# A change to a kernel

A Trainium2 kernel in Tile. Each change is traced through the code before it is run; then its result is given, and at the end why.

## The inputs

From the reference program:

~~~python
kernel_name = 'mk_seq_postln_d4_jaxref_r8_66d21c'
~~~

The reference program's inputs, by name, type and shape:

~~~text
L0_attn_tokens: float32 [8, 256, 128]
L0_attn_norm_w: float32 [128]
L0_attn_a: float32 [16, 64, 64]
L0_attn_b: float32 [16, 8, 64]
L0_attn_c: float32 [16, 64, 8]
L0_attn_skip: float32 [16, 8]
L0_attn_w_out: float32 [128, 128]
L0_attn_b_out: float32 [128]
L0_ffn_router_w: float32 [8, 128]
L0_ffn_w1: float32 [8, 128, 256]
L0_ffn_w2: float32 [8, 256, 128]
L1_attn_latent_queries: float32 [1, 64, 16, 8]
L1_attn_W_k: float32 [128, 128]
L1_attn_W_v: float32 [128, 128]
L1_attn_W_g: float32 [1024, 128]
L1_attn_W_p: float32 [128, 128]
L1_ffn_gate_w: float32 [64, 128]
L1_ffn_gate_bias: float32 [64]
L1_ffn_eg_w: float32 [64, 64, 128]
L1_ffn_eu_w: float32 [64, 64, 128]
L1_ffn_ed_w: float32 [64, 128, 64]
L1_ffn_sg_w: float32 [128, 128]
L1_ffn_su_w: float32 [128, 128]
L1_ffn_sd_w: float32 [128, 128]
L2_attn_Wq: float32 [128, 128]
L2_attn_Wk: float32 [128, 128]
L2_attn_Wv: float32 [128, 256]
L2_attn_Wg: float32 [128, 256]
L2_attn_Wgk: float32 [128, 4]
L2_attn_bgk: float32 [4]
L2_attn_Wo: float32 [256, 128]
L2_attn_gnorm_w: float32 [64]
L2_ffn_router_w: float32 [160, 128]
L2_ffn_expert_bias: float32 [160]
L2_ffn_w_gate: float32 [160, 64, 128]
L2_ffn_w_down: float32 [160, 128, 64]
L2_ffn_w_gate_shared: float32 [64, 128]
L2_ffn_w_down_shared: float32 [128, 64]
L3_attn_ln1_w: float32 [6, 128]
L3_attn_ln1_b: float32 [6, 128]
L3_attn_wq: float32 [6, 128, 128]
L3_attn_wk: float32 [6, 128, 128]
L3_attn_wv: float32 [6, 128, 128]
L3_attn_wo: float32 [6, 128, 128]
L3_attn_bo: float32 [6, 128]
L3_attn_ln2_w: float32 [6, 128]
L3_attn_ln2_b: float32 [6, 128]
L3_attn_w1: float32 [6, 128, 512]
L3_attn_w2: float32 [6, 512, 128]
L3_ffn_router_prob: float32 [4, 256, 4]
L3_ffn_norm_w: float32 [128]
L3_ffn_norm_b: float32 [128]
L3_ffn_q_w: float32 [128, 128]
L3_ffn_q_b: float32 [128]
L3_ffn_k_w: float32 [128, 128]
L3_ffn_k_b: float32 [128]
L3_ffn_v_w: float32 [128, 128]
L3_ffn_v_b: float32 [128]
L3_ffn_o_w: float32 [128, 128]
L3_ffn_o_b: float32 [128]
~~~

## The kernel

This version passes the check below. Parts that the changes do not touch are left out, as marked.

~~~python
from contextlib import ExitStack
import numpy as np
import concourse.bass as bass
import concourse.tile as tile
from concourse import mybir
from concourse.masks import make_identity
from concourse._compat import with_exitstack
F32 = mybir.dt.float32
I32 = mybir.dt.int32
U32 = mybir.dt.uint32
AF = mybir.ActivationFunctionType
ALU = mybir.AluOpType
AX = mybir.AxisListType
P = 128
B, T, D = 8, 256, 128
NT = B * T
NG = 4
GT = NT // NG
HT = NT // 2
TILE, BLOCK = 64, 8
NEG = -1.0e30
class Lane:
    def __init__(self, tc, ctx, i):
        self.i = i
        self.small = ctx.enter_context(tc.tile_pool(name=f"small{i}", bufs=3))
        self.x = ctx.enter_context(tc.tile_pool(name=f"x{i}", bufs=2))
        self.ps = ctx.enter_context(tc.tile_pool(name=f"ps_{i}", bufs=2, space=bass.MemoryType.PSUM))
        self.work = None
@with_exitstack
def tile_post_ln_blocks(ctx: ExitStack, tc: tile.TileContext, I, out: bass.AP):
    nc = tc.nc
    V, S, G, PE = nc.vector, nc.scalar, nc.gpsimd, nc.tensor
    const = ctx.enter_context(tc.tile_pool(name="const", bufs=1))
    xtp = ctx.enter_context(tc.tile_pool(name="xtp", bufs=4))
    lanes = [Lane(tc, ctx, i) for i in range(2)]
    dram = ctx.enter_context(tc.tile_pool(name="dram", bufs=1, space=bass.MemoryType.DRAM))
    def bank(pool):
        return pool.tile([P, 512], F32, tag=pool.name, name=pool.name)
    def quarters(t):
        return t.rearrange("p (a b) -> p a b", b=P)
    def load(pool, key, tag=None):
        ap = I[key]
        t = pool.tile(list(ap.shape), F32, tag=tag or key, name=tag or key)
        nc.sync.dma_start(out=t, in_=ap)
        return t
    def load_row(pool, key):
        n = I[key].shape[1]
        t = pool.tile([P, n], F32, tag=key, name=key)
        nc.sync.dma_start(out=t, in_=I[key].partition_broadcast(P))
# ... lines 50 to 67 stand in the diff
        for j in range(4):
# ... lines 69 to 75 stand in the diff
    def transpose4(src, pool):
        ps = quarters(bank(pool))
        for j in range(4):
            PE.transpose(ps[:, j, :], src[:, j, :], ident)
        return ps
    x, xT = [None] * NG, [None] * NG
    acc = [None] * NG
    def tokens(ln, src, tag="x"):
        t = ln.x.tile([P, 4, D], F32, tag=tag, name=tag)
        normalize(ln, t, src)
        return t
    def transposed(ln, src, pool, tag, bufs=None):
        t = pool.tile([P, GT], F32, tag=tag, name=tag, bufs=bufs)
# ... lines 89 to 92 left out
        xT[g] = transposed(ln, x[g], xtp, "xT")
# ... lines 94 to 97 left out
        xT[g] = transposed(ln, x[g], ln.x, "xi", 1)
    def l0_attn(x):
        TB = 16
        cols = [slice(32 * c, 32 * c + 32) for c in range(4)]
        low, high = slice(0, 64), slice(64, 128)
        with ExitStack() as es:
            wp = es.enter_context(tc.tile_pool(name="l0w", bufs=1))
            wk = es.enter_context(tc.tile_pool(name="l0k", bufs=2))
# ... lines 106 to 124 left out
            for g in range(NG):
# ... lines 126 to 134 left out
                for h in range(2):
                    i = 2 * g + h
                    src = ps[:, 2 * h : 2 * h + 2, :].rearrange("p a (b u) -> p (a b) u", u=2)
                    for u in range(2):
                        for e in range(2):
                            S.activation(
                                xd[:, :, u, e, i], src[:, :, u], AF.Copy,
                                scale=normd[:, 2 * u + e : 2 * u + e + 1],
                            )
                    V.tensor_scalar(xnT[:, :, :, i], src, normw, None, ALU.mult)
            ps_m = es.enter_context(tc.tile_pool(name="ps_s", bufs=4, space=bass.MemoryType.PSUM))
# ... lines 146 to 203 left out
            for g in range(NG):
                xb = wk.tile([P, 4, D], F32, tag="sq", name="xb")
# ... lines 206 to 220 left out
    def l0_experts(half):
# ... lines 222 to 225 left out
        def down(w, h, g, begin, end):
            PE.matmul(acc[g], lhsT=w, rhs=h, start=begin, stop=end, skip_group_check=True)
        for u in range(units):
            c = u % chunk
            if c == 0:
# ... lines 231 to 233 left out
                wd = mp.tile([P, chunk, P], F32, tag="wd", name="wd")
# ... lines 235 to 239 left out
            for i, g in enumerate(half):
                pu = bank(ps_m)
                PE.matmul(pu, lhsT=wu[:, c, :], rhs=xT[g], start=True, stop=True)
                h = mp.tile([P, GT], F32, tag="h", name="h", bufs=4)
                S.activation(h, pu, AF.Gelu)
                V.tensor_tensor(h, h, bc[:, i * GT : (i + 1) * GT], ALU.mult)
                todo.append((wd[:, c, :], h, g, u == 0, u == units - 1))
                if len(todo) > 2:
                    down(*todo.pop(0))
        while todo:
            down(*todo.pop(0))
    def to_dram(ln, g, comb_d, cg, n):
        ps = bank(ln.ps)
        for j in range(4):
            PE.transpose(ps[:n, j * P : (j + 1) * P], cg[:, j, :], ident)
        ct = ln.route.tile([P, GT], F32, tag="ct", name="ct")[:n]
# ... lines 256 to 274 stand in the diff
            if h == 0:
                PE.matmul(ps[:, 1, :], lhsT=ones[:, :P], rhs=sel[:, 0, :], start=False, stop=True, skip_group_check=True)
            else:
                PE.matmul(ps, lhsT=ones[:, :P], rhs=sums[:, :2, :], start=False, stop=True, skip_group_check=True)
            S.copy(rk[:, 2 * h : 2 * h + 2, :], ps)
        pc = bank(ln.ps)[:, :n]
        PE.matmul(pc, lhsT=ones[:, :P], rhs=sums[:, 2, :], start=True, stop=True)
        cnt = pp.tile([P, 160], F32, tag=f"cnt{g % 2}", name="cnt")[:, :n]
        V.tensor_copy(cnt, pc)
        upto[g], count[g] = rk, cnt
    def plan(half, r):
        n = r.n
# ... lines 287 to 321 stand in the diff
            V.max(out=p8[:, j, :], in_=at[:, j, :])
        p, q, rw = (ln.pick.tile([P, 4, k], U32, tag=f"pl{i}_{k}", name=f"pl{i}") for i in range(3))
        V.tensor_scalar(p, p8[:, :, :k], -1.0, None, ALU.add)
        V.tensor_scalar(rw, p, P - 1, 2, ALU.bitwise_and, ALU.logical_shift_left)
        V.tensor_scalar(q, p, 7, 3, ALU.logical_shift_right, ALU.bitwise_and)
        V.tensor_tensor(rw, rw, q, ALU.bitwise_or)
        V.tensor_scalar(p, p, 0xFFFFFFFF - (TILE * BLOCK - 1), None, ALU.bitwise_and)
        V.tensor_tensor(rw, rw, p, ALU.bitwise_or)
        row[g] = rw
        for j in range(4):
            for c in range(k):
                i = G.indirect_dma_start(
# ... lines 334 to 342 left out
        for j in range(4):
            for c in range(k):
                V.scalar_tensor_tensor(
                    junk, at[:, j, :], p8[:, j, c : c + 1], weight[g][:, j, :], ALU.is_equal, ALU.mult,
                    accum_out=w8[:, j, c : c + 1],
                )
        share[g] = w8
        wg, wu, wd = r.shared
# ... lines 351 to 356 left out
        py = quarters(bank(ln.ps))
        for j in range(4):
            PE.matmul(py[:, j, :], lhsT=h_[:, j * P : (j + 1) * P], rhs=wd, start=True, stop=True)
# ... lines 360 to 362 left out
    def silu2(pool, m, ps, w, src):
        ps = ps[:m]
        PE.matmul(ps, lhsT=w, rhs=src, start=True, stop=True)
        t = pool.tile([P, GT], F32, tag="sh", name="sh", bufs=1)[:m]
        S.activation(t, ps, AF.Tanh, scale=0.5)
        V.scalar_tensor_tensor(t, t, 1.0, ps, ALU.add, ALU.mult)
# ... lines 369 to 378 stand in the diff
                tc.add_manual_dep(
# ... lines 380 to 425 stand in the diff
            got = gp.tile([P, 8, D], F32, tag="got", name="got")
            for c in range(r.k):
                G.indirect_dma_start(
                    got[:, c, :], None, made[g // 2][: r.places, :], bass.IndirectOffsetOnAxis(row[g][:, j, c : c + 1], 0)
                )
# ... lines 431 to 435 left out
        xT[g] = transposed(ln, x[g], ln.x, "xi", 1)
    def top_k(ln, dst, vals, work, n, k):
        m8 = ln.small.tile([P, 8], F32, tag="m8", name="m8")
        w2 = ln.route.tile([P, 168], F32, tag="m_rep", name="m_rep", bufs=2)[:, : n + 8 - k]
        V.max(out=m8, in_=work)
        if k < 8:
            V.memset(m8[:, k:], NEG)
        V.match_replace(out=w2, in_to_replace=m8, in_values=work, imm_value=2.0 * NEG)
# ... lines 444 to 446 left out
        ps = bank(ln.ps)[:, : 4 * n].rearrange("p (a b) -> p a b", b=n)
# ... lines 448 to 451 left out
        return ln.route.tile([P, 56], F32, tag=tag, name=tag)[:, : 4 * n].rearrange("p (a b) -> p a b", b=n)
    def parts(ln, tag, *sizes):
        t = ln.work.tile([P, sum(4 * n for n in sizes)], F32, tag=tag, name=tag)
        at, out = 0, []
        for n in sizes:
            out.append(t[:, at : at + 4 * n].rearrange("p (a b) -> p a b", b=n))
            at += 4 * n
        return out
# ... lines 460 to 468 left out
    def l0_route(ln, g):
        lg, sel, ex = route_tile(ln, 14, "r1"), route_tile(ln, 8, "r2"), route_tile(ln, 8, "r3")
        ps = logits_of(ln, g, router0, 8)
# ... lines 472 to 480 left out
    def l1_route(ln, g):
        sc, ms, sel = parts(ln, "at", 64, 66, 64)
        S.activation(sc, logits_of(ln, g, routed1.router, 64), AF.Sigmoid)
        V.tensor_tensor(sc, sc, bias1.unsqueeze(1).to_broadcast([P, 4, 64]), ALU.add)
        gs = ln.small.tile([P, 4, 12], F32, tag="gs", name="gs")
# ... lines 486 to 503 left out
    def l2_route(ln, g):
        pr, sel, rk = parts(ln, "zb", 160, 160, 160)
# ... lines 506 to 521 left out
    def l1_attn(es):
        H, L = 16, 64
        sc = 1.0 / np.sqrt(8.0)
        wp = es.enter_context(tc.tile_pool(name="a1w", bufs=1))
        for ln in lanes:
            ln.work = es.enter_context(tc.tile_pool(name=f"a1k{ln.i}", bufs=1))
        wkT, wksT, wvT, wgT, wpT, qblk = (
            load(wp, "A1_" + k) for k in ("wk", "wks", "wv", "wg", "wp", "q")
        )
        cos, sin, cmask, bmask = (load(wp, "A1_" + k) for k in ("cos", "sin", "cmask", "bmask"))
        def run(ln, g):
            wk = ln.work
            kT = wk.tile([P, 4, L], F32, tag="kT", name="kT")
# ... lines 535 to 541 stand in the diff
            t = wk.tile([P, 4, L], F32, tag="rope", name="rope")
            for h in range(2):
# ... lines 544 to 550 stand in the diff
                    pv[:, h, :], lhsT=xa[:, 2 * h : 2 * h + 2, :].rearrange("p a b -> p (a b)"), rhs=wvT,
                    start=True, stop=True,
                )
            S.copy(vs, pv[:, :2, :])
            for jj in range(4):
                ps = bank(ln.ps).rearrange("p (j a c) -> p j a c", j=2, c=L)
                for j in range(2):
                    PE.matmul(ps[:, j], lhsT=qblk[:, 2 * jj + j, :], rhs=kT, start=True, stop=True)
                ps = ps.rearrange("p j a c -> p (j a) c")
                s = wk.tile([P, 8, L], F32, tag="s", name="s", bufs=2)
                V.scalar_tensor_tensor(
                    s, ps, sc, cmask.unsqueeze(1).to_broadcast([P, 8, L]), ALU.mult, ALU.add
# ... lines 563 to 569 stand in the diff
                V.reciprocal(z, z)
                V.tensor_tensor(s, s, bc_last(z, L), ALU.mult)
                pt = transpose4(s.rearrange("p (a n) c -> p a (n c)", n=2), ln.ps)
                S.copy(
                    pT[:, :, 2 * jj : 2 * jj + 2, :].rearrange("p b j c -> p j b c"),
                    pt.rearrange("p (j b) c -> p j b c", j=2),
                )
            xb = wk.tile([P, 4, D], F32, tag="xb", name="xb")
            wT = wk.tile([P, GT], F32, tag="wT", name="wT")
            for b in range(2):
                at = wk.tile([P, 8, D], F32, tag="at", name="at")
# ... lines 581 to 586 left out
                for h in range(2):
                    i = 2 * b + h
                    gs = wk.tile([P, H, L], F32, tag="gs", name="gs", bufs=2)
                    m = ln.small.tile([P, H], F32, tag="gm", name="gm")
                    for q in range(2):
                        pg = bank(ln.ps).rearrange("p (h l) -> p h l", l=L)
                        PE.matmul(
                            pg, lhsT=xT[g][:, i * P : (i + 1) * P],
                            rhs=wgT[:, q * 512 : (q + 1) * 512], start=True, stop=True,
                        )
                        mq = m[:, 8 * q : 8 * q + 8]
                        V.tensor_reduce(mq, pg, AX.X, ALU.max)
                        V.tensor_tensor(gs[:, 8 * q : 8 * q + 8, :], pg, bc_last(mq, L), ALU.subtract)
                    S.activation(gs, gs, AF.Exp, scale=sc)
# ... lines 601 to 607 stand in the diff
                        )
                        S.copy(gT[:, 4 * q : 4 * q + 4, h * P : (h + 1) * P], pt)
                pw = bank(ln.ps)[:, :T]
                for j in range(8):
                    PE.matmul(pw, lhsT=at[:, j, :], rhs=gT[:, j, :], start=(j == 0), stop=(j == 7))
                S.copy(wT[:, b * T : (b + 1) * T], pw)
            po = quarters(bank(ln.ps))
            for j in range(4):
                PE.matmul(po[:, j, :], lhsT=wT[:, j * P : (j + 1) * P], rhs=wpT, start=True, stop=True)
            V.tensor_tensor(xb, po, x[g], ALU.add)
            mixed(ln, g, xb)
        return run
    def l2_attn(es):
        H, DK, DV = 4, 32, 64
        wp = es.enter_context(tc.tile_pool(name="a2w", bufs=1))
# ... lines 623 to 629 stand in the diff
            qT = wk.tile([P, GT], F32, tag="qT", name="qT")
            kT = wk.tile([P, GT], F32, tag="kT", name="kT")
            z = small.tile([P, 4, H], F32, tag="z", name="z")
            V.tensor_tensor(
                z, logits_of(ln, g, wgk, H), bgk.unsqueeze(1).to_broadcast([P, 4, H]), ALU.add
            )
            e = small.tile([P, 4, H], F32, tag="e", name="e")
            S.activation(e, z, AF.Abs)
            S.activation(e, e, AF.Exp, scale=-1.0)
            S.activation(e, e, AF.Ln, bias=1.0)
            V.tensor_scalar(z, z, 0.0, None, ALU.min)
# ... lines 641 to 647 stand in the diff
                PE.matmul(pc[:, 2 * b + 1, :], lhsT=tri[:, P:], rhs=z[:, 2 * b, :], start=True, stop=False)
                PE.matmul(pc[:, 2 * b + 1, :], lhsT=tri[:, :P], rhs=z[:, 2 * b + 1, :], start=False, stop=True)
            ncum = small.tile([P, 4, H], F32, tag="ncum", name="ncum")
            V.tensor_scalar(ncum, pc, -1.0, None, ALU.mult)
            for w, t, f in ((wq, qT, DK**-0.5), (wkk, kT, 1.0)):
                ps = bank(ln.ps)
                PE.matmul(ps, lhsT=w, rhs=xT[g], start=True, stop=True)
                S.activation(t, ps, AF.Copy, scale=f)
            vs = wk.tile([P, 4, H * DV], F32, tag="vs", name="vs")
            gw = wk.tile([P, 4, H, DV], F32, tag="gw", name="gw")
            for j in range(4):
# ... lines 659 to 669 stand in the diff
                c0, c1 = b * T, b * T + P
                decs = []
                for h in range(H):
                    pd = bank(ln.ps)
                    PE.matmul(pd[:, :T], lhsT=zb[:, 2 * b, h, :], rhs=tri, start=True, stop=False)
                    PE.matmul(pd[:, P:T], lhsT=zb[:, 2 * b + 1, h, :], rhs=tri[:, :P], start=False, stop=True)
# ... lines 676 to 688 left out
                    decs.append(dec)
                po = bank(ln.ps)
                for h, dec in enumerate(decs):
                    hv = slice(h * DV, (h + 1) * DV)
                    o0, o1 = po[:, h * DV : (h + 1) * DV], po[:, 256 + h * DV : 256 + (h + 1) * DV]
# ... lines 694 to 696 left out
                o = wk.tile([P, 8, DV], F32, tag="o", name="o", bufs=2)
                po = po.rearrange("p (a d) -> p a d", d=DV)
                S.activation(o, po, AF.Square)
                ms = small.tile([P, 8], F32, tag="ms", name="ms")
# ... lines 701 to 709 stand in the diff
            py = quarters(bank(ln.ps))
            for b in range(2):
                for t in range(2):
                    for k in range(2):
                        PE.matmul(
                            py[:, 2 * b + t, :], lhsT=oTs[b][:, 2 * t + k, :], rhs=wo[:, k, :],
                            start=(k == 0), stop=(k == 1),
                        )
            V.tensor_tensor(xb, py, x[g], ALU.add)
            mixed(ln, g, xb)
        return run
    def l3_attn(es):
        H, DH, DEPTH = 8, 16, 6
        wp = es.enter_context(tc.tile_pool(name="a3w", bufs=1))
        ww = es.enter_context(tc.tile_pool(name="a3l", bufs=2))
        for ln in lanes:
            ln.work = es.enter_context(tc.tile_pool(name=f"a3k{ln.i}", bufs=1))
        lnp = {k: load(wp, "A3_" + k) for k in ("ln1_w", "ln1_b", "ln2_w", "ln2_b")}
        hmask = load(wp, "A3_hmask")
        bo = load_row(wp, "A3_bo")
        def normed(ln, src, k, i):
# ... lines 731 to 739 stand in the diff
            wk, small = ln.work, ln.small
            nT = normed(ln, y, "ln1", i)
            qs = wk.tile([P, 4 * H, DH], F32, tag="qs", name="qs")
            vs = wk.tile([P, 4, D], F32, tag="vs", name="vs")
            for hf in range(2):
                ps = bank(ln.ps).rearrange("p (s j d) -> p s j d", s=2, j=2)
                for j in range(2):
                    c = (2 * hf + j) * P
                    PE.matmul(ps[:, :, j, :], lhsT=nT[:, c : c + P], rhs=wqv, start=True, stop=True)
                qp = ps[:, 0, :, :].rearrange("p j (h d) -> p (j h) d", d=DH)
                qh = qs[:, 2 * H * hf : 2 * H * (hf + 1), :]
                m = small.tile([P, 2 * H], F32, tag="qm", name="qm")
                V.tensor_reduce(m, qp, AX.X, ALU.max)
                V.tensor_tensor(qh, qp, bc_last(m, DH), ALU.subtract)
                S.copy(vs[:, 2 * hf : 2 * hf + 2, :], ps[:, 1, :, :])
            S.activation(qs, qs, AF.Exp)
# ... lines 756 to 762 stand in the diff
            nm = small.tile([P, 2], F32, tag="nm", name="nm")
            kz = small.tile([P, 2], F32, tag="kz", name="kz")
            V.tensor_reduce(nm, pk.rearrange("p (b t) -> p b t", b=2), AX.X, ALU.max, negate=True)
            for b in range(2):
                S.activation(
                    ek[:, b, :], pk[:, b * T : (b + 1) * T], AF.Exp, bias=nm[:, b : b + 1],
                    accum_out=kz[:, b : b + 1],
# ... lines 770 to 772 left out
            S.copy(ks, transpose4(ek.rearrange("p b (t c) -> p (b t) c", c=P), ln.ps))
            qT = wk.tile([P, GT], F32, tag="qT", name="qT")
# ... lines 775 to 789 left out
                )
            aT = wk.tile([P, GT], F32, tag="aT", name="aT")
            S.copy(aT, pa)
            po = quarters(bank(ln.ps))
# ... lines 794 to 802 stand in the diff
            for f in range(4):
                ph = bank(ln.ps)
                PE.matmul(ph, lhsT=w1[:, f * P : (f + 1) * P], rhs=nT, start=True, stop=True)
                S.activation(hT[:, f, :], ph, AF.Copy, scale=0.01)
                V.tensor_tensor(hT[:, f, :], ph, hT[:, f, :], ALU.max)
            po = quarters(bank(ln.ps))
            for j in range(4):
                for f in range(4):
                    PE.matmul(
                        po[:, j, :], lhsT=hT[:, f, j * P : (j + 1) * P], rhs=w2[:, f, :],
                        start=(f == 0), stop=(f == 3),
                    )
            y2 = wk.tile([P, 4, D], F32, tag="y2", name="y2")
            V.tensor_tensor(y2, po, y1, ALU.add)
            return y2
        def run(half):
            y = {g: x[g] for g in half}
            for i in range(DEPTH):
                w = [load(ww, f"A3_{k}{i}", tag=k) for k in ("wqv", "wk", "wo", "w1", "w2")]
                for g in half:
                    y[g] = layer(lanes[g % 2], y[g], i, *w)
            for g in half:
                ln = lanes[g % 2]
                xb = ln.work.tile([P, 4, D], F32, tag="zn", name="xb")
# ... lines 827 to 829 left out
    def l3_ffn(es):
        H, DH, SEG = 8, 16, 64
        width = [D >> e for e in range(4)]
        sc = D**-0.5
        wp = es.enter_context(tc.tile_pool(name="f3w", bufs=1))
        wq, wkk, wv, wo, nw, nb, qb, kb = (
# ... lines 836 to 838 left out
        for ln in lanes:
# ... lines 840 to 843 left out
        ob = wp.tile([P, 2, D], F32, tag="ob", name="ob")
        G.memset(ob, 0.0)
        for e in range(4):
            nc.sync.dma_start(
                out=ob[(e % 2) * SEG : (e % 2 + 1) * SEG, e // 2, : width[e]],
                in_=I["F3_ob"][:, : width[e]].partition_broadcast(SEG),
            )
        def run(ln, g, banks):
            wk = ln.work
            turn = [0]
            def score():
                turn[0] += 1
                return bank(banks[turn[0] % len(banks)])
# ... lines 857 to 863 stand in the diff
            for w, bias, t in ((wq, qb, q), (wkk, kb, k)):
                for r in range(2):
                    ps = score().rearrange("p (b e c) -> p b e c", b=2, e=4)
                    for e in range(4):
                        m = width[e]
                        PE.matmul(ps[:, :, e, :], lhsT=w[:m, r, :], rhs=nT[:m, :, e, :], start=True, stop=True)
                    S.activation(
                        t[:, r, :], ps.rearrange("p b e c -> p (b e c)"), AF.Identity, bias=bias[:, r : r + 1]
                    )
            pv = quarters(bank(ln.ps))
# ... lines 874 to 886 left out
            at = wk.tile([P, 4, D], F32, tag="qs", name="at")
            for b in range(2):
# ... lines 889 to 903 left out
                for r in range(2):
# ... lines 905 to 914 left out
                    po = bank(ln.ps)[:, :T]
# ... lines 916 to 934 left out
            xb = wk.tile([P, 4, D], F32, tag="y1", name="xb")
            for t in range(2):
# ... lines 937 to 942 left out
                for s in range(2):
                    m, sp = width[2 * t + s], slice(s * SEG, (s + 1) * SEG)
# ... lines 945 to 950 left out
    first, second = (0, 1), (2, 3)
    def stage(shut, run, route, half, r):
        for g in half:
            ln = lanes[g % 2]
# ... lines 955 to 957 left out
        plan(half, r)
    def gather1(ln, g):
        gather(ln, g, routed1)
    def gather2(ln, g):
        gather(ln, g, routed2)
    with ExitStack() as moe:
        mw = moe.enter_context(tc.tile_pool(name="moe_s", bufs=1, side="right"))
# ... lines 965 to 970 stand in the diff
            xp = es.enter_context(tc.tile_pool(name="x0", bufs=NG))
            for g in range(NG):
                x0.append(xp.tile([P, 4, D], F32, tag="x0", name="x0"))
                nc.sync.dma_start(
                    out=x0[g], in_=I["x"][g * GT : (g + 1) * GT, :].rearrange("(j p) d -> p j d", p=P)
                )
            router0, upper = load(mw, "F0_router"), load(mw, "upper")
# ... lines 978 to 1001 stand in the diff
        with ExitStack():
            for ln in lanes:
                ln.route = rs.enter_context(tc.tile_pool(name=f"route{ln.i}", bufs=1, side="right"))
            es = rs.enter_context(ExitStack())
            with ExitStack() as dense:
                mp = dense.enter_context(tc.tile_pool(name="moe", bufs=2, side="right"))
                for g in range(NG):
                    l0_route(lanes[g % 2], g)
                l0_experts(first)
                run = l1_attn(es)
                stage(close, run, l1_route, first, routed1)
                l0_experts(second)
            sp = moe.enter_context(tc.tile_pool(name="sp", bufs=2, side="right"))
# ... lines 1015 to 1031 left out
    last = l3_ffn(ctx)
# ... lines 1033 to 1035 left out
    more = [ctx.enter_context(tc.tile_pool(name=f"ps_x{i}", bufs=2, space=bass.MemoryType.PSUM)) for i in range(2)]
    for g in second:
        last(lanes[g % 2], g, [lanes[g % 2].ps, more[g % 2]])
def _layout(d):
# ... lines 1040 to 1047 left out
    zb = np.zeros((16, 8, 2, 8, 64), f)
# ... lines 1049 to 1077 left out
    o["A1_q"] = z.reshape(P, 8, P)
    inv = f(1.0) / f(10000.0) ** (np.arange(0, 8, 2, dtype=f) / f(8))
    pos = (128 * np.arange(2)[:, None] + np.arange(64)[None]).astype(f)
    ang = pos[None] * inv[(np.arange(P) % 8) // 2][:, None, None]
    o["A1_cos"] = np.cos(ang).astype(f)
    o["A1_sin"] = (np.sin(ang) * np.where(np.arange(P) % 2, 1, -1)[:, None, None]).astype(f)
    lat = np.arange(P)
    o["A1_cmask"] = np.where(np.arange(64)[None] <= lat[:, None] % 64, 0, NEG).astype(f)
    o["A1_bmask"] = (
        (2 * np.arange(8)[None, :, None] + lat[:, None, None] // 64) == lat[None, None, :] // 8
# ... lines 1088 to 1108 stand in the diff
    o["A2_mask"] = np.where(later, 0, NEG).astype(f)
    for k in ("ln1_w", "ln1_b", "ln2_w", "ln2_b"):
        o["A3_" + k] = a["L3_attn_" + k].T
    o["A3_bo"] = a["L3_attn_bo"].reshape(1, -1)
    o["A3_hmask"] = (lat[:, None] // 16 == lat[None] // 16).astype(f)
    for i in range(6):
        o[f"A3_wqv{i}"] = np.concatenate([a["L3_attn_wq"][i], a["L3_attn_wv"][i]], 1)
        for k in ("wk", "wo", "w1"):
            o[f"A3_{k}{i}"] = a["L3_attn_" + k][i]
        o[f"A3_w2{i}"] = rows_of(a["L3_attn_w2"][i])
    def spread(w):
        z = np.zeros(w.shape[:-1] + (2, 4, 32), w.dtype)
# ... lines 1121 to 1146 left out
~~~

## The check

Each version is built for the chip and then run in the instruction-level simulator with its race detector on. The run must end, and the outputs must be finite and agree with the reference within bounds. A version can fail by a data race, a semaphore race, a deadlock, NaN or inf, wrong values, a read of memory that it has not written, or a refusal by the build. The simulator fills memory that was never written with NaN and refuses most reads of bytes that still belong to an earlier tile. Tile gives a tile its slot at its first write; tiles of one tag take their slots in the order in which the code first writes them, while other ready work may be reordered; a deadlock over slots is found when the kernel is built. The race detector takes semaphore waits and drains, with what follows from them, as order. Queue order serves between TensorE's matmuls and transposes, except in the row-tile case below; on another engine it does not order a compute instruction's write after an earlier compute instruction's read, whatever the distance. It also counts as data races, when nothing orders them, two engines on one PSUM bank and 32-partition quadrant, reads included; two matmuls from different row tiles of one tiling mode into one bank and quadrant; and two Pool instructions in which different Q7 cores both read or both write the same 16 partitions, the cores being counted from each operand's start partition. A wait on an engine's compute instruction covers its earlier compute instructions. Most reads of SBUF or PSUM bytes last written under another tensor's name are refused, padding included.

## Change 1, to the kernel above

~~~diff
--- before.py
+++ after.py
@@ -50,18 +50,29 @@
         return t
     ident = const.tile([P, P], F32, tag="ident", name="ident")
     make_identity(nc, ident)
-    nhalf = const.tile([P, 16], F32, tag="nhalf", name="nhalf")
-    G.memset(nhalf, -0.5)
+    magic = const.tile([P, 16], U32, tag="magic", name="magic")
+    V.memset(magic, 0x5F3759E0)
     ones = const.tile([P, 160], F32, tag="ones", name="ones")
     V.memset(ones, 1.0)
     def bc_last(ap, n):
         return ap.unsqueeze(len(ap.shape)).to_broadcast(list(ap.shape) + [n])
     def inv_sqrt(ln, var, n, eps, scale=1.0):
-        t = ln.small.tile([P, n], F32, tag="rs_t", name="rs_t")
-        r = ln.small.tile([P, n], F32, tag="rs_r", name="rs_r")
-        V.tensor_scalar(t, var, scale, eps, ALU.mult, ALU.add)
-        G.tensor_tensor(out=r, in0=t, in1=nhalf[:, :n], op=ALU.pow)
-        return r
+        def t(tag, dt=F32):
+            return ln.small.tile([P, n], dt, tag=f"{tag}{n}", name=tag)
+        v, i, y, a, b = t("rs_v"), t("rs_i", U32), t("rs_y"), t("rs_a"), t("rs_b")
+        V.tensor_scalar(v, var, scale, eps, ALU.mult, ALU.add)
+        V.tensor_scalar(i, v.bitcast(U32), 1, 0xFFFFFFFF, ALU.logical_shift_right, ALU.bitwise_xor)
+        V.tensor_tensor(i, i, magic[:, :n], ALU.add)
+        g = i.bitcast(F32)
+        V.tensor_tensor(a, g, g, ALU.mult)
+        V.scalar_tensor_tensor(a, a, -1.0, v, ALU.mult, ALU.mult)
+        V.tensor_scalar(b, a, 0.375, 0.875, ALU.mult, ALU.add)
+        V.scalar_tensor_tensor(b, a, 1.0, b, ALU.add, ALU.mult)
+        V.scalar_tensor_tensor(y, b, 1.0, g, ALU.add, ALU.mult)
+        V.tensor_tensor(a, y, y, ALU.mult)
+        V.scalar_tensor_tensor(a, a, -0.5, v, ALU.mult, ALU.mult)
+        V.scalar_tensor_tensor(y, a, 1.5, y, ALU.add, ALU.mult)
+        return y
     def normalize(ln, dst, src, eps=1e-5):
         st = ln.small.tile([P, 4, 6], F32, tag="bn_st", name="bn_st")
         mv = ln.small.tile([P, 4, 2], F32, tag="bn_mv", name="bn_mv")
@@ -69,7 +80,13 @@
             V.bn_stats(st[:, j, :], src[:, j, :])
             V.bn_aggr(mv[:, j, :], st[:, j, :])
         r = inv_sqrt(ln, mv[:, :, 1], 4, eps)
-        for j in range(4):
+        off = ln.small.tile([P, 2], F32, tag="bn_off", name="bn_off")
+        V.scalar_tensor_tensor(off, mv[:, 2:, 0], -1.0, r[:, 2:], ALU.mult, ALU.mult)
+        for j in range(2):
+            S.activation(
+                dst[:, 2 + j, :], src[:, 2 + j, :], AF.Identity, bias=off[:, j : j + 1], scale=r[:, 2 + j : 3 + j]
+            )
+        for j in range(2):
             V.tensor_scalar(
                 dst[:, j, :], src[:, j, :], mv[:, j, 0:1], r[:, j : j + 1], ALU.subtract, ALU.mult
             )
@@ -256,19 +273,20 @@
         S.copy(ct, ps[:n])
         nc.sync.dma_start(out=comb_d[g // 2][:, (g % 2) * GT : (g % 2 + 1) * GT], in_=ct)
     class Routed:
-        def __init__(self, n, k, gated, keys, router, shared):
-            self.n, self.k, self.gated, self.keys = n, k, gated, keys
+        def __init__(self, name, n, k, gated, router, shared):
+            self.name, self.n, self.k, self.gated = name, n, k, gated
             self.router, self.shared = router, shared
-            self.blocks = -(-(HT * k // TILE + n) // BLOCK)
+            self.first = n // BLOCK
+            self.blocks = self.first + HT * k // TILE // BLOCK
             self.places = self.blocks * BLOCK * TILE
     chosen, upto, count, weight = [None] * NG, [None] * NG, [None] * NG, [None] * NG
     row, share = [None] * NG, [None] * NG
     placing, owner = [[], []], [None, None]
     def ranks(ln, g, sel, cg, rk, sums, n):
         chosen[g], weight[g] = sel, cg
-        G.tensor_tensor(out=sums[:, 0, :], in0=sel[:, 0, :], in1=sel[:, 1, :], op=ALU.add)
+        V.tensor_tensor(sums[:, 0, :], sel[:, 0, :], sel[:, 1, :], ALU.add)
         for j in range(2):
-            G.tensor_tensor(out=sums[:, j + 1, :], in0=sums[:, j, :], in1=sel[:, j + 2, :], op=ALU.add)
+            V.tensor_tensor(sums[:, j + 1, :], sums[:, j, :], sel[:, j + 2, :], ALU.add)
         for h in range(2):
             ps = bank(ln.ps)[:, : 2 * n].rearrange("p (a b) -> p a b", b=n)
             PE.matmul(ps, lhsT=upper, rhs=sel[:, 2 * h : 2 * h + 2, :], start=True, stop=False, skip_group_check=True)
@@ -287,35 +305,39 @@
         def t(tag, dt=F32):
             return pp.tile([P, 160], dt, tag=tag, name=tag)[:, :n]
         c0, c1 = (count[g] for g in half)
-        total, whole, size, end, begin, begin1 = t("total"), t("whole", U32), t("size"), t("end"), t("begin"), t("begin1")
-        V.tensor_tensor(total, c0, c1, ALU.add)
-        V.tensor_scalar(whole, total, TILE - 1.0, None, ALU.add)
+        whole, size, end, jump = t("whole", U32), t("size"), t("end"), t("jump")
+        V.tensor_tensor(size, c0, c1, ALU.add)
+        V.tensor_scalar(size, size, TILE - 1.0, TILE - 1.0, ALU.add, ALU.max)
+        V.tensor_copy(whole, size)
         V.tensor_scalar(whole, whole, 0xFFFFFFFF - (TILE - 1), None, ALU.bitwise_and)
-        V.tensor_copy(size, whole)
+        V.tensor_scalar(size, whole, -float(TILE), 0.0, ALU.add, ALU.max)
         V.tensor_tensor_scan(end, ones[:, :n], size, 0.0, ALU.mult, ALU.add)
-        V.tensor_tensor(begin, end, size, ALU.subtract)
-        V.tensor_tensor(begin1, begin, c0, ALU.add)
-        tiles = r.blocks * BLOCK
-        cols = -(-tiles // P)
-        et = pp.tile([P, 3], F32, tag="et", name="et")
-        for c in range(cols):
-            V.scalar_tensor_tensor(
-                total, end, tile_at[:, c : c + 1], ones[:, :n], ALU.is_le, ALU.mult, accum_out=et[:, c : c + 1]
-            )
-        ei = pp.tile([P, 3], I32, tag="ei", name="ei")
-        V.tensor_scalar(ei[:, :cols], et[:, :cols], n - 1.0, None, ALU.min)
+        et = pp.tile([P, 1], F32, tag="et", name="et")
+        own = pp.tile([P, 160], F32, tag="own_c", name="own_c")[:, :n]
+        V.scalar_tensor_tensor(own, end, tile_at, ones[:, :n], ALU.is_le, ALU.mult, accum_out=et)
+        ei = pp.tile([P, 1], I32, tag="ei", name="ei")
+        V.tensor_scalar(ei, et, n - 1.0, None, ALU.min)
         ed = owner_d[half[0] // 2]
-        nc.sync.dma_start(out=ed.rearrange("o (c p) -> p (o c)", p=P)[:, :cols], in_=ei[:, :cols])
-        own = pp.tile([1, 3 * P], I32, tag="own", name="own", bufs=2)
-        nc.sync.dma_start(out=own[:, : cols * P], in_=ed[:, : cols * P])
+        nc.sync.dma_start(out=ed.rearrange("o p -> p o"), in_=ei)
+        own = pp.tile([1, P], I32, tag="own", name="own", bufs=2)
+        nc.sync.dma_start(out=own, in_=ed)
         owner[half[0] // 2] = own
+        V.tensor_tensor(end, end, size, ALU.subtract)
+        V.scalar_tensor_tensor(jump, end, TILE * (n - 1.0), first_at[:, :n], ALU.add, ALU.subtract)
         placing[half[0] // 2] = []
-        for g, b in zip(half, (begin, begin1)):
-            place(lanes[g % 2], g, r, b)
-    def place(ln, g, r, begin):
+        for g, c in zip(half, (None, c0)):
+            place(lanes[g % 2], g, r, c, jump)
+    def place(ln, g, r, before, jump):
         n, k, h = r.n, r.k, g // 2
         at = upto[g]
-        V.tensor_tensor(at, at, begin.unsqueeze(1).to_broadcast([P, 4, n]), ALU.add)
+        if before is not None:
+            V.tensor_tensor(at, at, before.unsqueeze(1).to_broadcast([P, 4, n]), ALU.add)
+        far = parts(ln, r.spare, n)[0]
+        V.scalar_tensor_tensor(
+            far, at, float(TILE), jump.unsqueeze(1).to_broadcast([P, 4, n]), ALU.is_gt, ALU.mult
+        )
+        V.tensor_tensor(at, at, first_at[:, :n].unsqueeze(1).to_broadcast([P, 4, n]), ALU.add)
+        V.tensor_tensor(at, at, far, ALU.add)
         V.tensor_tensor(at, at, chosen[g], ALU.mult)
         p8 = ln.pick.tile([P, 4, 8], F32, tag="p8", name="p8")
         for j in range(4):
@@ -369,10 +391,12 @@
         return t
     def routed_experts(half, r):
         hf = half[0] // 2
-        gk, dk = r.keys
         wide = 2 if r.gated else 1
+        n = wide * TILE
+        numbers = []
         for blk in range(r.blocks):
             rows = slice(blk * BLOCK * TILE, (blk + 1) * BLOCK * TILE)
+            own = blk < r.first
             xb = sp.tile([P, 4, D], F32, tag="xb", name="xb", bufs=3)
             ld = nc.sync.dma_start(out=xb, in_=placed[hf][rows, :].rearrange("(p c) d -> p c d", c=4)).ins
             for i in placing[hf]:
@@ -380,46 +404,73 @@
                     ld, i.name, mybir.DependencyInfo(mybir.DependencyClass.Sync, mybir.DependencyReason.DATA),
                     reason="rows of the block",
                 )
-            wg = sp.tile([P, BLOCK, 2 * TILE], F32, tag="wg", name="wg")[:, :, : wide * TILE]
-            wd = sp.tile([P, BLOCK // 2, D], F32, tag="wd", name="wd")
-            for i in range(BLOCK):
-                e = nc.sync.value_load(
-                    owner[hf][0:1, blk * BLOCK + i : blk * BLOCK + i + 1], min_val=0, max_val=r.n - 1
-                )
-                nc.sync.dma_start(out=wg[:, i, :], in_=I[gk][bass.ds(e, 1), :, :].rearrange("e p n -> p (e n)"))
-                lo = (i % 2) * TILE
-                nc.sync.dma_start(
-                    out=wd[lo : lo + TILE, i // 2, :], in_=I[dk][bass.ds(e, 1), :, :].rearrange("e p n -> p (e n)")
-                )
+            w = sp.tile([P, BLOCK * 3 * TILE], F32, tag="w", name="w")
+            if own:
+                es = slice(blk * BLOCK, (blk + 1) * BLOCK)
+                wg = w[:, : BLOCK * n].rearrange("p (i c) -> p i c", c=n)
+                wd = w[:, BLOCK * n : BLOCK * (n + TILE)].rearrange("p (i c) -> p i c", c=D)
+                nc.sync.dma_start(out=wg, in_=I[r.name + "_wg"][:, es, :])
+                nc.sync.dma_start(out=wd, in_=I[r.name + "_wd"][:, es.start // 2 : es.stop // 2, :])
+            else:
+                wt = w[:, : BLOCK * (n + TILE)].rearrange("p (i c) -> p i c", c=n + TILE)
+                if not numbers:
+                    at = (blk - r.first) * BLOCK
+                    numbers = list(nc.values_load_multi_w_load_instructions(
+                        owner[hf][0:1, at : at + BLOCK], engines=(mybir.EngineType.SP,),
+                        min_val=0, max_val=r.n - 1,
+                        skip_runtime_bounds_check_because="a count of experts, at most the last one",
+                    )[1])
+                for i in range(BLOCK):
+                    e = numbers.pop(0)
+                    nc.sync.dma_start(
+                        out=wt[:, i, :], in_=I[r.name + "_w"][bass.ds(e, 1), :, :].rearrange("e p n -> p (e n)")
+                    )
+                wg, wd = wt[:, :, :n], wt[:, :, n:]
+            xg = sp.tile([P, GT], F32, tag="xg", name="xg")
             pt = transpose4(xb, ps_m)
-            xg = sp.tile([P, GT], F32, tag="xg", name="xg")
-            S.copy(quarters(xg), pt)
-            pg = bank(ps_m).rearrange("p (u a b) -> p u a b", u=2, b=TILE)
+            if r.gated:
+                S.copy(quarters(xg), pt)
+            else:
+                V.tensor_copy(quarters(xg), pt)
+            m = GT // 2 if own else GT
+            h = sp.tile([P, GT], F32, tag="h", name="h")[:, :m]
+            pgs = []
             for u in range(wide):
+                pg = bank(ps_m)[:, :m].rearrange("p (a b) -> p a b", b=TILE)
                 for i in range(BLOCK):
-                    lo = (i % 2) * TILE
-                    PE.matmul(
-                        pg[lo : lo + TILE, u, i // 2, :], lhsT=wg[:, i, u * TILE : (u + 1) * TILE],
-                        rhs=xg[:, i * TILE : (i + 1) * TILE], start=True, stop=True,
-                    )
-            h = sp.tile([P, BLOCK // 2, TILE], F32, tag="h", name="h")
-            S.activation(h, pg[:, 0], AF.Tanh, scale=0.5)
-            V.scalar_tensor_tensor(h, h, 1.0, pg[:, 0], ALU.add, ALU.mult)
+                    for half_ in (i % 2,) if own else range(2):
+                        PE.matmul(
+                            pg[half_ * TILE : (half_ + 1) * TILE, i // 2 if own else i, :],
+                            lhsT=wg[:, i, u * TILE : (u + 1) * TILE],
+                            rhs=xg[:, i * TILE : (i + 1) * TILE], start=True, stop=True,
+                        )
+                pgs.append(pg.rearrange("p a b -> p (a b)"))
+            S.activation(h, pgs[0], AF.Tanh, scale=0.5)
+            V.scalar_tensor_tensor(h, h, 1.0, pgs[0], ALU.add, ALU.mult)
             if r.gated:
-                V.tensor_tensor(h, h, pg[:, 1], ALU.mult)
-            po = quarters(bank(ps_m))
-            for i in range(BLOCK):
-                lo = (i % 2) * TILE
-                PE.matmul(
-                    po[lo : lo + TILE, i // 2, :], lhsT=h[lo : lo + TILE, i // 2, :], rhs=wd[lo : lo + TILE, i // 2, :],
-                    start=True, stop=True,
-                )
+                V.tensor_tensor(h, h, pgs[1], ALU.mult)
+            h = h.rearrange("p (a b) -> p a b", b=TILE)
+            po = [bank(ps_m) for _ in range(1 if own else 2)]
+            for i in range(0, BLOCK, 2):
+                for a in range(2):
+                    for b in range(2):
+                        if own and a != b:
+                            continue
+                        k = slice(a * TILE, (a + 1) * TILE)
+                        out_ = po[0 if own else a]
+                        c, m = i // 2, D if own else TILE
+                        PE.matmul(
+                            out_[b * TILE : (b + 1) * TILE, c * m : (c + 1) * m],
+                            lhsT=h[k, i // 2 if own else i + b, :], rhs=wd[k, i // 2 if own else i + b, :],
+                            start=True, stop=True,
+                        )
             ob = sp.tile([P, 4, D], F32, tag="ob", name="ob")
-            if r.gated:
-                S.copy(ob, po)
+            if own:
+                S.copy(ob, quarters(po[0]))
             else:
-                V.tensor_copy(ob, po)
-            nc.sync.dma_start(out=made[hf][rows, :].rearrange("(p c) d -> p c d", c=4), in_=ob)
+                for a in range(2):
+                    S.copy(ob[:, :, a * TILE : (a + 1) * TILE], po[a][:, : 4 * TILE].rearrange("p (c d) -> p c d", d=TILE))
+            S.dma_start(out=made[hf][rows, :].rearrange("(p c) d -> p c d", c=4), in_=ob)
     def gather(ln, g, r):
         y = x[g]
         for j in range(4):
@@ -535,7 +586,7 @@
             vs = wk.tile([P, 2, D], F32, tag="vs", name="vs")
             pT = wk.tile([P, 2, 8, P], F32, tag="pT", name="pT")
             xa = wk.tile([P, 4, L], F32, tag="xa", name="xa")
-            G.tensor_copy(xa, quarters(xT[g])[:, :, :L])
+            S.copy(xa, quarters(xT[g])[:, :, :L])
             pk, pr = (bank(ln.ps)[:, : 4 * L].rearrange("p (a b) -> p a b", b=L) for _ in range(2))
             PE.matmul(pk, lhsT=wkT, rhs=xa, start=True, stop=True)
             PE.matmul(pr, lhsT=wksT, rhs=xa, start=True, stop=True)
@@ -544,7 +595,7 @@
                 k2 = kT[:, 2 * h : 2 * h + 2, :]
                 V.tensor_tensor(k2, pk[:, 2 * h : 2 * h + 2, :], cos, ALU.mult)
                 V.tensor_tensor(t[:, 2 * h : 2 * h + 2, :], pr[:, 2 * h : 2 * h + 2, :], sin, ALU.mult)
-                G.tensor_tensor(out=k2, in0=k2, in1=t[:, 2 * h : 2 * h + 2, :], op=ALU.add)
+                V.tensor_tensor(k2, k2, t[:, 2 * h : 2 * h + 2, :], ALU.add)
             pv = quarters(bank(ln.ps))
             for h in range(2):
                 PE.matmul(
@@ -563,7 +614,7 @@
                 )
                 m = ln.small.tile([P, 8], F32, tag="m", name="m")
                 V.tensor_reduce(m, s, AX.X, ALU.max)
-                G.tensor_tensor(out=s, in0=s, in1=bc_last(m, L), op=ALU.subtract)
+                V.tensor_tensor(s, s, bc_last(m, L), ALU.subtract)
                 S.activation(s, s, AF.Exp)
                 z = ln.small.tile([P, 8], F32, tag="z", name="z")
                 V.tensor_reduce(z, s, AX.X, ALU.add)
@@ -601,7 +652,7 @@
                     z = ln.small.tile([P, H], F32, tag="gz", name="gz")
                     V.tensor_reduce(z, gs, AX.X, ALU.add)
                     V.reciprocal(z, z)
-                    G.tensor_tensor(out=gs, in0=gs, in1=bc_last(z, L), op=ALU.mult)
+                    V.tensor_tensor(gs, gs, bc_last(z, L), ALU.mult)
                     for q in range(2):
                         pt = transpose4(
                             gs[:, 8 * q : 8 * q + 8, :].rearrange("p (j h) l -> p j (h l)", h=2), ln.ps
@@ -623,7 +674,8 @@
         for ln in lanes:
             ln.work = es.enter_context(tc.tile_pool(name=f"a2k{ln.i}", bufs=1))
         wq, wkk, wvg, wgk, wo = (load(wp, "A2_" + k) for k in ("wq", "wk", "wvg", "wgk", "wo"))
-        bgk, gnorm = load_row(wp, "A2_bgk"), load_row(wp, "A2_gnorm")
+        bgk, gnorm = load_row(wp, "A2_bgk"), load(wp, "A2_gnorm")
+        V.tensor_scalar(wo, wo, gnorm, 0.5, ALU.mult, ALU.mult)
         tri, cmask = load(wp, "A2_tri"), load(wp, "A2_mask")
         def run(ln, g):
             wk, small = ln.work, ln.small
@@ -641,7 +693,7 @@
             V.tensor_tensor(z, z, e, ALU.subtract)
             V.tensor_scalar(z, z, 1.0 / 16.0, None, ALU.mult)
             zb = wk.tile([P, 4, H, P], F32, tag="zb", name="zb")
-            G.tensor_copy(zb, bc_last(z, P))
+            S.copy(zb, bc_last(z, P))
             pc = bank(ln.ps)[:, : 4 * H].rearrange("p (a b) -> p a b", b=H)
             for b in range(2):
                 PE.matmul(pc[:, 2 * b, :], lhsT=tri[:, :P], rhs=z[:, 2 * b, :], start=True, stop=True)
@@ -659,11 +711,9 @@
                 ps = bank(ln.ps)
                 PE.matmul(ps, lhsT=xT[g][:, j * P : (j + 1) * P], rhs=wvg, start=True, stop=True)
                 V.tensor_copy(vs[:, j, :], ps[:, :256])
-                S.activation(gw[:, j, :, :], ps[:, 256:].rearrange("p (h d) -> p h d", d=DV), AF.Silu)
-                G.tensor_tensor(
-                    out=gw[:, j, :, :], in0=gw[:, j, :, :],
-                    in1=gnorm.unsqueeze(1).to_broadcast([P, H, DV]), op=ALU.mult,
-                )
+                pg = ps[:, 256:].rearrange("p (h d) -> p h d", d=DV)
+                S.activation(gw[:, j, :, :], pg, AF.Tanh, scale=0.5)
+                V.scalar_tensor_tensor(gw[:, j, :, :], gw[:, j, :, :], 1.0, pg, ALU.add, ALU.mult)
             xb = wk.tile([P, 4, D], F32, tag="xb", name="xb")
             oTs = []
             for b in range(2):
@@ -701,9 +751,7 @@
                 V.tensor_reduce(ms, o, AX.X, ALU.add)
                 r = inv_sqrt(ln, ms, 8, 1e-5, 1.0 / DV)
                 V.tensor_tensor(o, po, bc_last(r, DV), ALU.mult)
-                G.tensor_tensor(
-                    out=o, in0=o, in1=gw[:, 2 * b : 2 * b + 2, :, :].rearrange("p a h d -> p (a h) d"), op=ALU.mult
-                )
+                V.tensor_tensor(o, o, gw[:, 2 * b : 2 * b + 2, :, :].rearrange("p a h d -> p (a h) d"), ALU.mult)
                 oT = wk.tile([P, 4, P], F32, tag="oT", name="oT", bufs=2)
                 S.copy(oT, transpose4(o.rearrange("p (k h) d -> p k (h d)", h=2), ln.ps))
                 oTs.append(oT)
@@ -731,9 +779,9 @@
             zn = ln.work.tile([P, 4, D], F32, tag="zn", name="zn")
             normalize(ln, zn, src)
             t = ln.work.tile([P, GT], F32, tag="nT", name="nT")
-            V.tensor_scalar(
-                quarters(t), transpose4(zn, ln.ps), lnp[k + "_w"][:, i : i + 1], lnp[k + "_b"][:, i : i + 1],
-                ALU.mult, ALU.add,
+            S.activation(
+                quarters(t), transpose4(zn, ln.ps), AF.Identity,
+                bias=lnp[k + "_b"][:, i : i + 1], scale=lnp[k + "_w"][:, i : i + 1],
             )
             return t
         def layer(ln, y, i, wqv, wkk, wo, w1, w2):
@@ -756,7 +804,7 @@
             z = small.tile([P, 4 * H], F32, tag="qz", name="qz")
             V.tensor_reduce(z, qs, AX.X, ALU.add)
             V.reciprocal(z, z)
-            G.tensor_tensor(out=qs, in0=qs, in1=bc_last(z, DH), op=ALU.mult)
+            V.tensor_tensor(qs, qs, bc_last(z, DH), ALU.mult)
             pk = bank(ln.ps)
             PE.matmul(pk, lhsT=wkk, rhs=nT, start=True, stop=True)
             ek = wk.tile([P, 2, T], F32, tag="ek", name="ek")
@@ -794,9 +842,7 @@
             for j in range(4):
                 PE.matmul(po[:, j, :], lhsT=aT[:, j * P : (j + 1) * P], rhs=wo, start=True, stop=True)
             y1 = wk.tile([P, 4, D], F32, tag="y1", name="y1")
-            G.tensor_tensor(
-                out=y1, in0=y, in1=bo[:, i * D : (i + 1) * D].unsqueeze(1).to_broadcast([P, 4, D]), op=ALU.add
-            )
+            V.tensor_tensor(y1, y, bo[:, i * D : (i + 1) * D].unsqueeze(1).to_broadcast([P, 4, D]), ALU.add)
             V.tensor_tensor(y1, po, y1, ALU.add)
             nT = normed(ln, y1, "ln2", i)
             hT = wk.tile([P, 4, GT], F32, tag="hT", name="hT")
@@ -857,7 +903,7 @@
             zn = wk.tile([P, 4, D], F32, tag="zn", name="zn")
             normalize(ln, zn, x[g])
             nT = wk.tile([P, GT], F32, tag="nT", name="nT")
-            V.tensor_scalar(nT, transpose4(zn, ln.ps).rearrange("p j c -> p (j c)"), nw, nb, ALU.mult, ALU.add)
+            S.activation(quarters(nT), transpose4(zn, ln.ps), AF.Identity, bias=nb, scale=nw)
             nT = nT.rearrange("p (b e c) -> p b e c", b=2, e=4)
             qk = wk.tile([P, 2, 2, GT], F32, tag="hT", name="qk")
             q, k = qk[:, 0], qk[:, 1]
@@ -965,6 +1011,8 @@
         pp = moe.enter_context(tc.tile_pool(name="plan", bufs=1, side="right"))
         for ln in lanes:
             ln.pick = moe.enter_context(tc.tile_pool(name=f"pick{ln.i}", bufs=2, side="right"))
+        first_at = mw.tile([P, 160], F32, tag="first_at", name="first_at")
+        G.iota(first_at, pattern=[[TILE, 160]], base=0, channel_multiplier=0, allow_small_or_imprecise_dtypes=True)
         comb0 = [dram.tile([8, HT], F32, tag=f"comb0{h}", name=f"comb0{h}") for h in range(2)]
         x0 = []
         with ExitStack() as es:
@@ -978,24 +1026,26 @@
             tile_at = load(mw, "tile_at")
             bias1, bias2 = load_row(mw, "F1_gate_bias"), load_row(mw, "F2_bias")
             routed1 = Routed(
-                64, 6, True, ("F1_wg", "F1_wd"), load(mw, "F1_gate_w"),
+                "F1", 64, 6, True, load(mw, "F1_gate_w"),
                 tuple(load(mw, k) for k in ("F1_sg", "F1_su", "F1_sd")),
             )
             routed2 = Routed(
-                160, 8, False, ("F2_wg", "F2_wd"), load(mw, "F2_router"),
+                "F2", 160, 8, False, load(mw, "F2_router"),
                 (load(mw, "F2_sg"), None, load(mw, "F2_sd")),
             )
+            routed1.spare, routed2.spare = "xb", "gw"
             l0_attn(x0)
         places = max(routed1.places, routed2.places)
         placed = [dram.tile([places, D], F32, tag=f"placed{h}", name=f"placed{h}") for h in range(2)]
         made = [dram.tile([places, D], F32, tag=f"made{h}", name=f"made{h}") for h in range(2)]
-        owner_d = [dram.tile([1, 3 * P], I32, tag=f"owner{h}", name=f"owner{h}") for h in range(2)]
-        zero = mw.tile([P, 4 * D], F32, tag="zero", name="zero")
+        owner_d = [dram.tile([1, P], I32, tag=f"owner{h}", name=f"owner{h}") for h in range(2)]
+        zero = mw.tile([P, D], F32, tag="zero", name="zero")
         V.memset(zero, 0.0)
         for h in range(2):
             for b in range(places // (4 * P)):
                 nc.sync.dma_start(
-                    out=placed[h][b * 4 * P : (b + 1) * 4 * P, :].rearrange("(p c) d -> p (c d)", c=4), in_=zero
+                    out=placed[h][b * 4 * P : (b + 1) * 4 * P, :].rearrange("(p c) d -> p c d", c=4),
+                    in_=zero.unsqueeze(1).to_broadcast([P, 4, D]),
                 )
         ps_m = moe.enter_context(tc.tile_pool(name="ps_m", bufs=4, space=bass.MemoryType.PSUM))
         rs = moe
@@ -1088,21 +1138,25 @@
     ).astype(f)
     o["F1_gate_w"] = a["L1_ffn_gate_w"].T
     o["F1_gate_bias"] = a["L1_ffn_gate_bias"].reshape(1, 64)
-    o["F1_wg"] = np.concatenate([a["L1_ffn_eg_w"], a["L1_ffn_eu_w"]], 1).transpose(0, 2, 1)
-    o["F1_wd"] = a["L1_ffn_ed_w"].transpose(0, 2, 1)
+    def tiled(name, gates, down):
+        w = np.concatenate(gates, 1).transpose(0, 2, 1)
+        d = down.transpose(0, 2, 1)
+        o[name + "_wg"] = w.transpose(1, 0, 2)
+        o[name + "_wd"] = d.reshape(-1, P, D).transpose(1, 0, 2)
+        o[name + "_w"] = np.concatenate([w, d.reshape(-1, 64, 2, 64).transpose(0, 2, 1, 3).reshape(-1, P, 64)], 2)
+    tiled("F1", [a["L1_ffn_eg_w"], a["L1_ffn_eu_w"]], a["L1_ffn_ed_w"])
+    tiled("F2", [a["L2_ffn_w_gate"]], a["L2_ffn_w_down"])
     o["F1_sg"], o["F1_su"], o["F1_sd"] = (a[f"L1_ffn_{k}_w"].T for k in ("sg", "su", "sd"))
     o["F2_router"] = a["L2_ffn_router_w"].T
     o["F2_bias"] = a["L2_ffn_expert_bias"].reshape(1, 160)
-    o["F2_wg"] = a["L2_ffn_w_gate"].transpose(0, 2, 1)
-    o["F2_wd"] = a["L2_ffn_w_down"].transpose(0, 2, 1)
     o["F2_sg"] = a["L2_ffn_w_gate_shared"].T
     o["F2_sd"] = a["L2_ffn_w_down_shared"].T
     o["upper"] = np.triu(np.ones((P, P), f))
-    o["tile_at"] = (TILE * np.arange(3 * P, dtype=f)).reshape(3, P).T
+    o["tile_at"] = (TILE * np.arange(P, dtype=f)).reshape(P, 1)
     o["A2_wq"], o["A2_wk"], o["A2_wgk"] = (a["L2_attn_" + k] for k in ("Wq", "Wk", "Wgk"))
     o["A2_wvg"] = np.concatenate([a["L2_attn_Wv"], a["L2_attn_Wg"]], 1)
     o["A2_bgk"] = a["L2_attn_bgk"].reshape(1, 4)
-    o["A2_gnorm"] = a["L2_attn_gnorm_w"].reshape(1, 64)
+    o["A2_gnorm"] = np.tile(a["L2_attn_gnorm_w"], 2).reshape(P, 1)
     o["A2_wo"] = rows_of(a["L2_attn_Wo"])
     later = np.arange(T)[None] >= np.arange(P)[:, None]
     o["A2_tri"] = later.astype(f)
~~~

### Trace

1. Hunks in order.
- Constants: `nhalf` is replaced by U32 `magic`; `inv_sqrt` becomes a bit-trick seed plus two refinements on VectorE, tags `rs_*{n}`.
- `normalize`: quarters 2, 3 move to ScalarE; new tile `off`.
- `Routed`: `first`, new `blocks`; `ranks` adds move from G to V.
- `plan`/`place`: one own tile per expert plus overflow tiles; new `own_c`, `jump`, `far`; `et`, `ei`, `own` shrink.
- `routed_experts`: tag `w`, batched register loads, more `ps_m` banks, store issued from ScalarE.
- l1 hunks: G to S or V.
- l2: `gnorm` and 0.5 folded into `wo`; Silu becomes Tanh form; G to S or V.
- l3: affine steps to ScalarE; G to V.
- Main: `first_at` iota, `spare` tags, `owner_d` `[1, P]`, broadcast `zero`.
- `_layout`: `tiled`, `tile_at` `[P, 1]`, `A2_gnorm` `[P, 1]`.

2. Seed in `inv_sqrt`. Take v = 1.0, bits 0x3F800000. `logical_shift_right` 1 gives 0x1FC00000; `bitwise_xor` 0xFFFFFFFF gives 0xE03FFFFF = 3,762,290,687. Both are bit operations and exact. Next is `V.tensor_tensor(i, i, magic[:, :n], ALU.add)` with magic 0x5F3759E0 = 1,597,463,008. The sum is 5,359,753,695, above 4,294,967,295. The wanted seed 0x3F7759DF (about 0.966) is that sum minus 2^32, so the trick needs a wrapping 32-bit add. Is the overflow general? It occurs whenever `bits >> 1` is below magic. For finite positive v, `bits >> 1` is at most 0x3FBFFFFF, so every element of every call overflows.

3. Does VectorE wrap? The Trainium skill, "VectorE: DVE Perf Modes", states that the engine computes in fp32, converts integer operands, and is exact only below 2^24. The Trainium skill, "GPSIMD Engine Reference", gives the exact wrapping 32-bit add as a property of GpSimd's `TENSOR_TENSOR`. This add sits on V. By the VectorE page the ALU would hold about 5.36e9 in fp32 and would have to write it as U32, out of range. How that conversion ends, the Trainium skill does not say. Rounding alone, 512 units at that size, would be harmless to a seed; the range would be the fault. A clamp yields 0xFFFFFFFF, and `g = i.bitcast(F32)` is then a NaN pattern. `a = g*g`, `b`, `y` all inherit it, and `normalize` multiplies every token by `r`. A conversion that drops the high bit would leave a usable seed.

4. Refinement algebra, given a good g. `a = -g²v`; with e = 1 + a, `b = e(0.375a + 0.875) = e/2 + 3e²/8`; `y = (1 + b)g`; then `y(1.5 - 0.5y²v)`. Both are correct steps. All five tiles are written before being read. Whether left-out lines still name `nhalf` cannot be seen.

5. `normalize`: `off = -mean*r` for quarters 2, 3, so `src*r + off` equals `(src - mean)*r`. `off[:, j]` pairs with `r[:, 2 + j]`. S and V write disjoint quarters of `dst`, and Tile orders same-bank pairs if `src` is PSUM.

6. Counts. routed1: `first` = 8, overflow 1024·6/64/8 = 12, blocks 20; old value ceil(160/8) = 20. routed2: 20 + 16 = 36; old ceil(288/8) = 36. Overflow tiles are 96 and 128, within the 128 entries of `own`; the last load reads `at` = 120..127. Overflow tiles needed, the sum of ceil(c/64) - 1, never exceed 96 or 128.

7. `plan`. c = 0: 63 masks to 0, minus 64, clamps to 0. c = 64: 127 masks to 64, size 0. c = 65: 128, size 64. `et` reads `end` before `end` is overwritten with the begins; Tile orders that pair. `jump = begin + 64(n-1) - 64e`. `upper` includes the diagonal, so ranks start at 1. Rank r ≤ 64 lands at 64e + r; r > 64 lands at 64n + begin + (r - 64), and `-1.0` makes it zero-based. 64n equals `first`·512, the start of the overflow blocks. `first_at` is written by the iota before either use.

8. `far`. It takes tag `xb` (256 of 512 columns) or `gw` (640 of 1024) in `ln.work`, one slot each. `at` lives in tags `wT` and `zb`, so `far` does not wait on its own input. The earlier `xb` ends in `mixed` and `gw` in the `o` multiply, both before `plan`. `far` is written whole before its read. No slot cycle shows.

9. `ps_m`, four slots, overflow gated block: `pt`, `pg`, `pg`, `po[0]`, `po[1]`. The fifth request needs one free slot; `pt` is released by the copy into `xg`, which depends on nothing later. Own blocks take at most four.

10. Row tiles. `pg` matmuls use all 128 rows and write column halves. Own block, i = 0: a = b = 0 writes `po[0][0:64, 0:128]`, a = b = 1 writes `po[0][64:128, 0:128]`; different row tiles meet in one bank but in quadrants 0-1 against 2-3. Overflow block: row tile a writes only `po[a]`, i = 6 ending at column 256, and the copy reads `[:, :256]`, all written.

11. Weights. Own gated: `wg` columns 0..1024, `wd` 1024..1536 as 4×128; ungated 0..512 and 512..1024. `_wd` puts expert 2j + a on partitions 64a upward, matching `h[k, i // 2]`. Overflow: `_w` puts output half a on partitions 64a upward, `h` is computed on both halves, and `ob[:, :, 64a:64a+64]` takes `po[a]`. Tile i + b lands on partition half b, column i//2, as the row mapping expects.

12. DMAs. The `zero` source repeats with step 0; the Trainium skill, "DMA: Bandwidth & Descriptors", allows a repeating source and forbids only a repeated destination, and each `placed` row is named once. The store to `made` from the ScalarE queue is a plain copy into a pool tile that Tile tracks for `gather`. The manual edges on `ld` remain. The multi-register load cannot be judged from the printed lines.

13. l2 gate: `(tanh(x/2) + 1)·x = 2·silu(x)`, cancelled by the 0.5 in `wo`. `oT` has partition h·64 + d, and `np.tile(..., 2)` gives `gnorm[p % 64]`, so the row scaling fits. The other G-to-V and V-to-S moves have fp32 SBUF or single-PSUM operands and keep their arithmetic. SBUF: tag `w` has 1536 columns, as `wg` plus `wd` had; `h` grows 1 KiB per slot while `zero` loses 1.5 KiB.

14. Weighing. Routing, banks and slots close. The U32 add on VectorE overflows on every schedule and at the first `inv_sqrt` call, ahead of all routing code. The likeliest result is an all-ones word read as NaN and spread through the normalised tokens. A wrapping conversion would let the version pass; that is the smaller chance. The forecast is NaN.

Verdict before the run: it produces NaN or inf (chance of passing: 22 in 100).

### Result

The version passed the check. It also gave the right result on a Trainium2 chip.

## Why change 1 passed

A near version failed with a data race:

~~~text
PsumBankConflict: PSUM bank conflict (core 0): PE WRITE(ps_m_8902) and the earlier PE WRITE(ps_m_8902) both use PSUM bank 4, partitions 0-31, and nothing orders them: the earlier instruction is PE instruction #5677 and engine PE is only synchronized with PE instructions through #5670. PSUM collision: two Tensor Engine matmuls from different row tiles (stationary operands at SBUF partitions 0 and 64, tiling mode 64x64) write the same PSUM bank quadrant (partitions 0-63 and 0-63) without ordering. The PE array runs different row tiles of one tiling mode concurrently; on trn2 this is NRT error 1004 (PSUM_COLLISION) at 4 or more fp32 columns per matmul and silently wrong sums at 1-2 columns.
[cut]
~~~

From that version to this one:

~~~diff
--- before.py
+++ after.py
@@ -451,19 +451,24 @@
                 V.tensor_tensor(h, h, pgs[1], ALU.mult)
             h = h.rearrange("p (a b) -> p a b", b=TILE)
-            po = quarters(bank(ps_m))
+            po = [bank(ps_m) for _ in range(1 if own else 2)]
             for i in range(0, BLOCK, 2):
                 for a in range(2):
-                    for b in (0, 1):
-                        k = slice(a * TILE, (a + 1) * TILE)
+                    for b in range(2):
                         if own and a != b:
                             continue
-                        cols = slice(0, D) if own else k
+                        k = slice(a * TILE, (a + 1) * TILE)
+                        out_ = po[0 if own else a]
+                        c, m = i // 2, D if own else TILE
                         PE.matmul(
-                            po[b * TILE : (b + 1) * TILE, i // 2, cols],
+                            out_[b * TILE : (b + 1) * TILE, c * m : (c + 1) * m],
                             lhsT=h[k, i // 2 if own else i + b, :], rhs=wd[k, i // 2 if own else i + b, :],
                             start=True, stop=True,
                         )
             ob = sp.tile([P, 4, D], F32, tag="ob", name="ob")
-            S.copy(ob, po)
+            if own:
+                S.copy(ob, quarters(po[0]))
+            else:
+                for a in range(2):
+                    S.copy(ob[:, :, a * TILE : (a + 1) * TILE], po[a][:, : 4 * TILE].rearrange("p (c d) -> p c d", d=TILE))
             S.dma_start(out=made[hf][rows, :].rearrange("(p c) d -> p c d", c=4), in_=ob)
     def gather(ln, g, r):
@@ -845,5 +850,6 @@
                 ph = bank(ln.ps)
                 PE.matmul(ph, lhsT=w1[:, f * P : (f + 1) * P], rhs=nT, start=True, stop=True)
-                S.activation(hT[:, f, :], ph, AF.Prelu, alpha=0.01)
+                S.activation(hT[:, f, :], ph, AF.Copy, scale=0.01)
+                V.tensor_tensor(hT[:, f, :], ph, hT[:, f, :], ALU.max)
             po = quarters(bank(ln.ps))
             for j in range(4):
~~~

The most exposed place is the down projection of an overflow block in `routed_experts`. There `lhsT=h[k, ...]` starts at partition 0 for a = 0 and 64 for a = 1, which makes two row tiles, and each writes both partition halves b.

The message, the check and the Trainium skill, "PSUM — Partial Sum Buffer", state the same rule: different row tiles of one tiling mode may not write one bank and quadrant unordered.

The near version had one bank, `po = quarters(bank(ps_m))`. With b = 0, a = 0 wrote columns 0..63 and a = 1 wrote columns 64..127 of `po[0:64, i // 2]`. Those are the message's two row tiles: a `ps_m` bank, stationary operands at partitions 0 and 64, output partitions 0-63 twice. Disjoint columns do not help.

This version closes it with `po = [bank(ps_m) for _ in range(1 if own else 2)]` and `out_ = po[0 if own else a]`, one bank per row tile. Own blocks, like the kernel before the change, share a bank safely: `if own and a != b: continue` holds row tile a to partitions 64a..64a+63.

The U32 add in `inv_sqrt` does exceed 2^32: 5,359,753,695 for v = 1.0. The correct results in the simulator and on the chip show that it still left a usable seed. By what mechanism, no run shows.

The trace in hindsight. Steps 3 and 14 went wrong. The numbers of step 2 recount correctly, and the overflow stands in the passing version. Step 3 admitted "How that conversion ends, the Trainium skill does not say", then followed one branch: "A clamp yields 0xFFFFFFFF". Step 14 promoted it to "The likeliest result is an all-ones word read as NaN". Saturation was assumed. The cited page limits exactness to below 2^24, and step 3 itself found rounding harmless.

No printed line proves the wrap. The code shows only that the xor with 0xFFFFFFFF plus `0x5F3759E0` forms 0x5F3759DF minus `bits >> 1` modulo 2^32, followed by two refinements. The point was open, not a finding, and the trace had found no other fault; it had only left unseen whether hidden lines name `nhalf` (step 4) and how the multi-register load behaves (step 12). Step 10 reached the real hazard, "row tile a writes only `po[a]`", and closed it correctly; step 14 should have named it and forecast a pass.

To carry over. When 64-row matmuls of one tiling mode take `lhsT` from partitions 0 and 64, list bank and output partitions per row tile; row tiles that share both need separate PSUM tiles, or a wait or an explicit drain between them. An overflowing U32 add on VectorE is an open question, not grounds for forecasting NaN: this one gave a usable seed.
